# A change to a kernel

A Trainium2 kernel in raw Bass. Each change is traced through the code before it is run; then its result is given, and at the end why.

## The inputs

From the reference program:

~~~python
kernel_name = 'mk_metaformer_d1_conv_nhwc256_r4_212c16'
~~~

The reference program's inputs, by name, type and shape:

~~~text
x: float32 [8, 16, 16, 64]
L0_conv_w_in: float32 [64, 64]
L0_conv_b_in: float32 [64]
L0_conv_dw_kernel: float32 [3, 3, 1, 64]
L0_conv_dw_bias: float32 [64]
L0_conv_ln_gamma: float32 [64]
L0_conv_ln_beta: float32 [64]
L0_conv_w_off: float32 [64, 144]
L0_conv_b_off: float32 [144]
L0_conv_w_mask: float32 [64, 72]
L0_conv_b_mask: float32 [72]
L0_conv_w_out: float32 [64, 64]
L0_conv_b_out: float32 [64]
L0_ffn_Wr: float32 [64, 8]
L0_ffn_br: float32 [8]
L0_ffn_ln_g: float32 [8, 64]
L0_ffn_ln_b: float32 [8, 64]
L0_ffn_W1: float32 [8, 64, 256]
L0_ffn_b1: float32 [8, 256]
L0_ffn_W2: float32 [8, 256, 64]
L0_ffn_b2: float32 [8, 64]
~~~

## The kernel

This version passes the check below. Parts that the changes do not touch are left out, as marked.

~~~python
from contextlib import ExitStack
import concourse.bass as bass
from concourse import mybir
F32 = mybir.dt.float32
F16 = mybir.dt.float16
ALU = mybir.AluOpType
ACT = mybir.ActivationFunctionType
AX = mybir.AxisListType
P = 128
B, H, W, C = 8, 16, 16, 64
G, K2 = 8, 9
GC = C // G
Q = G // 2
S = G * K2
TILES = B * H * W // P
TP = 4
CHUNKS = TILES // TP
NT = TP * P
HW = H * W
CELLS, LOC = 4, 5
KC = H * CELLS
NV = GC * 2 * LOC
# ... lines 23 to 27 left out
QC = C // 2
E, HID = 8, 256
HC = HID // P
HR = 4
WR = 4
W_SCALE = 2.0 ** 8
V_SCALE = 2.0 ** 6
Z_SCALE = 2.0 ** 8
W1_SCALE = 2.0 ** 6
TAP_SCALE = 2.0 ** 6
NR = 97
# ... lines 39 to 59 left out
DVE_AT = [dict(DVE_BODY) for _ in range(CHUNKS)]
POOL_AT = [dict(POOL_BODY) for _ in range(CHUNKS)]
STEPS = [n / 2 for n in range(2 * NP)]
FIRST = -(-6 * TP // PB)
def units_done(j, n):
    ahead = sum(n > at for at in PE_AT[j]["table"]) if j + 1 < CHUNKS else 0
# ... lines 66 to 71 stand in the diff
_at = 0
for _name, _n in (("ident", P), ("ubase", S), ("vbase", 2 * S), ("pix", H), ("loc", LOC), ("thr", CELLS - 1),
                  ("before", E * E), ("mhalf", 4)):
# ... lines 75 to 77 left out
def build(nc, x, affine, taps, biases, vectors, W1, b1, W2, b2, table, out):
    x_d = x.rearrange("b h w c -> (b h w) c").rearrange("(t p) c -> p t c", p=P)
    out_d = out.rearrange("b h w c -> (b h w) c").rearrange("(t p) c -> p t c", p=P)
    with ExitStack() as ctx:
        def sb(name, shape, dtype=F32):
            return ctx.enter_context(nc.sbuf_tensor(name, shape, dtype))
        def bank(name, banks=1):
# ... lines 85 to 88 left out
        x_tok = sb("x_tok", [P, TILES, C])
        aff = sb("aff", [C + 1, 2 * C + 3 * S + E])
        w_in_s = aff[0:C, 0:C]
        w_out_s = aff[:, C:2 * C]
# ... lines 93 to 110 left out
        b_r = sb("b_r", [P, E])
# ... lines 112 to 118 left out
        w2_s = sb("w2_s", [P, E * HC, C])
        b2_col = sb("b2_col", [P, E // 2])
        ident = const[:, CI["ident"][0]:CI["ident"][1]]
        mhalf = const[:, CI["mhalf"][0]:CI["mhalf"][1]]
        before = const[:, CI["before"][0]:CI["before"][1]]
# ... lines 124 to 157 left out
        py = sb("py", [P, TP * S])
# ... lines 159 to 184 left out
        samp = sb("samp", [P, TP + 1, G, GC])
        samp_t = sb("samp_t", [C + 1, NT])
        x2 = sb("x2", [P, TP, C])
        out_s = x_tok
        y_st = sb("y_st", [P, TP, 6])
        y_mv = sb("y_mv", [P, TP, 2])
        y_ve = sb("y_ve", [P, 2, TP])
        y_r = sb("y_r", [P, 2, TP])
        y_s = sb("y_s", [P, TP])
        zn = sb("zn", [P, TP + 1, C])
        zn_both = sb("zn_both", [P, NT], F16)
        zn_high = sb("zn_high", [NR, NT], F16)
        lg = sb("lg", [P, TP, E])
        lmax = sb("lmax", [P, TP])
        le = sb("le", [P, TP, E])
        lx = sb("lx", [P, TP, E])
        cmp_gt = sb("cmp_gt", [P, TP, E, E])
        cmp_eq = sb("cmp_eq", [P, TP, E, E])
        rank = sb("rank", [P, TP, E])
        rank_eq = sb("rank_eq", [P, TP, E])
        top = sb("top", [P, TP, E])
        ptop = sb("ptop", [P, TP, E])
        psm = sb("psm", [P, TP])
        prs = sb("prs", [P, TP])
        wexp = sb("wexp", [P, TP, E])
# ... lines 210 to 213 left out
        y_sb = sb("y_sb", [P, E // 2, 2 * P])
        yb = sb("yb", [P, 2, E, C])
        ysum = sb("ysum", [P, 2, C])
# ... lines 217 to 225 stand in the diff
        s_x_rest = sem("s_x_rest")
        s_tab = sem("s_tab")
# ... lines 228 to 242 left out
        s_znl = sem("s_znl")
        s_chain = sem("s_chain")
# ... lines 245 to 247 left out
        s_xpad = sem("s_xpad")
# ... lines 249 to 256 left out
        s_y_ve = sem("s_y_ve")
        s_y_r = sem("s_y_r")
# ... lines 259 to 282 left out
        s_samp = sem("s_samp")
        s_sT = sem("s_sT")
        s_st = sem("s_st")
        s_proj = sem("s_proj")
        s_x2 = sem("s_x2")
        s_zn = sem("s_zn")
        s_znT = sem("s_znT")
        s_znt = sem("s_znt")
# ... lines 291 to 293 left out
        s_b2 = sem("s_b2")
        s_lg = sem("s_lg")
        s_lg_rd = sem("s_lg_rd")
        s_le = sem("s_le")
        s_lx = sem("s_lx")
        s_h = sem("s_h")
        s_ht = sem("s_ht")
        s_y_mm = sem("s_y_mm")
        s_ysb = sem("s_ysb")
        s_yt = sem("s_yt")
        s_y_rd = sem("s_y_rd")
        s_out = sem("s_out")
        s_st_out = sem("s_st_out")
# ... lines 307 to 309 left out
        def _(sp):
            sp.dma_start(x_tok[:, 0:TP, :], x_d[:, 0:TP, :]).then_inc(s_x, 16)
            sp.dma_start(const[:], table).then_inc(s_tab, 16)
            sp.dma_start(aff[:], affine).then_inc(s_wa, 16)
            sp.dma_start(rows_in[0:K2, :], taps.rearrange("o (k c) -> (o k) c", k=K2)).then_inc(s_wa, 16)
            sp.dma_start(rows_in[K2:K2 + 2, :], biases.rearrange("o (n c) -> (o n) c", n=2)).then_inc(s_wa, 16)
            sp.dma_start(bias_raw[:], biases[:, 0:C]).then_inc(s_wa, 16)
            sp.dma_start(vec[:], vectors).then_inc(s_wa, 16)
            sp.dma_start(x_tok[:, TP:TILES, :], x_d[:, TP:TILES, :]).then_inc(s_x_rest, 16)
            sp.dma_start(w1_raw, W1).then_inc(s_wd, 16)
            sp.dma_start(bias_1, b1).then_inc(s_wd, 16)
# ... lines 321 to 330 stand in the diff
            def then(ins):
                steps[0] += 1
                ins.then_inc(s_tree, 1)
                pool.wait_ge(s_tree, steps[0])
            def input_rstd(a):
                pool.wait_ge(s_x_ve, a + 1)
                pool.tensor_tensor(x_rstd[:], x_ve[:], mhalf, ALU.pow).then_inc(s_x_rstd, 1)
# ... lines 338 to 346 stand in the diff
                then(pool.tensor_tensor(p[:, 0:3, :], p[:, 0:3, :], p[:, 3:6, :], ALU.add))
                then(pool.tensor_tensor(p[:, 0, :], p[:, 0, :], p[:, 1, :], ALU.add))
                pool.tensor_tensor(p[:, 5, :], p[:, 0, :], p[:, 2, :], ALU.add).then_inc(s_tap, 1)
            def combine(d, i):
                pool.wait_ge(s_y_rd, 2 * d + i + 1)
                then(pool.tensor_tensor(yb[:, :, 0:4, :], yb[:, :, 0:4, :], yb[:, :, 4:8, :], ALU.add))
                then(pool.tensor_tensor(yb[:, :, 0:2, :], yb[:, :, 0:2, :], yb[:, :, 2:4, :], ALU.add))
                then(pool.tensor_tensor(yb[:, :, 0, :], yb[:, :, 0, :], yb[:, :, 1, :], ALU.add))
                pool.tensor_tensor(out_s[:, d * TP + 2 * i:d * TP + 2 * i + 2, :], yb[:, :, 0, :], x2[:, 2 * i:2 * i + 2, :],
                                   ALU.add).then_inc(s_out, 1)
# ... lines 357 to 385 left out
            for j in range(CHUNKS):
                has_d, at = j > 0, POOL_AT[j]
                for n in STEPS:
# ... lines 389 to 393 left out
                    if has_d and n == at["inner_rstd"]:
                        inner_rstd(j - 1)
                    if j + 2 < CHUNKS and n == at["input_rstd"]:
                        input_rstd(j + 2)
# ... lines 398 to 404 stand in the diff
            def mark(ins):
                chain[0] += 1
                ins.then_inc(s_chain, 1)
                return chain[0]
            def link(ins):
                dve.wait_ge(s_chain, mark(ins))
            seen = {}
            def selections():
# ... lines 413 to 434 left out
                link(dve.scalar_tensor_tensor(coef_hi[:], sel_row[:], sel_col[:, 1:2], sel_u[:], ALU.mult, ALU.add))
                dve.tensor_scalar(coef_hi[:], coef_hi[:], sel_col[:, 3:4], None, ALU.add).then_inc(s_selc, 1)
            def selection_rows():
                dve.wait_ge(s_selc, 1)
                for sel, coef in ((sel_hi, coef_hi), (sel_lo, coef_lo)):
# ... lines 440 to 454 stand in the diff
            def input_stats(a):
                moments(x_st, x_mv, x_tok[:, a * TP:(a + 1) * TP, :])
# ... lines 457 to 462 left out
            def input_low(a):
# ... lines 464 to 467 left out
                dve.tensor_copy(xpad[:, 2, :, 1:H + 1, 0:W - 1], xpad[:, 1, :, 1:H + 1, 1:W]).then_inc(s_xpad, 1)
# ... lines 469 to 510 left out
            def clamps(a):
                logit = taps_of(a)[1]
                dve.wait_ge(s_chain, seen["pos"])
                n_pyc = mark(dve.tensor_scalar(pyc[:], py[:], 0.0, float(H - 1), ALU.max, ALU.min))
                dve.wait_ge(s_chain, seen["mx"])
# ... lines 516 to 520 left out
                dve.wait_ge(s_chain, n_pyc)
# ... lines 522 to 535 left out
            def rows(a):
                dve.wait_ge(s_chain, seen["y0"])
                n_fr = mark(dve.tensor_tensor(by_q(fr), by_q(pyc), row(F_Y0), ALU.subtract))
                seen["csq"] = mark(dve.tensor_tensor(by_q(csq), row(F_CELL), row(F_CELL), ALU.mult))
                dve.wait_ge(s_chain, n_fr)
                seen["frq"] = mark(dve.tensor_scalar(frq[:], fr[:], FINE, -0.5, ALU.mult, ALU.add))
            def fractions(a):
                seen["ysq"] = mark(dve.tensor_tensor(by_q(ysq), row(F_Y0), row(F_Y0), ALU.mult))
                dve.wait_ge(s_chain, seen["frq"])
                n_f = mark(dve.tensor_scalar(row(F_FR), by_q(frq), ROUND, -ROUND, ALU.add, ALU.add))
                dve.wait_ge(s_chain, n_f)
                seen["wf"] = mark(dve.scalar_tensor_tensor(by_q(wf), row(F_Y0), 0.5, row(F_FR), ALU.add, ALU.mult))
            def products(a):
                dve.scalar_tensor_tensor(row(F_LOW), by_q(fr), FINE, row(F_FR), ALU.mult, ALU.subtract)
                dve.wait_ge(s_chain, seen["wf"])
                n_wh = mark(dve.tensor_copy(row(F_WH), by_q(wf)))
                dve.wait_ge(s_chain, max(seen["csq"], seen["ysq"]))
                dve.tensor_tensor(row(F_SQ), by_q(ysq), by_q(csq), ALU.add)
                dve.wait_ge(s_chain, n_wh)
# ... lines 555 to 559 left out
            def columns(a):
                dve.wait_ge(s_chain, seen["uloc"])
                dve.tensor_tensor(dl[:], uloc[:].unsqueeze(2).to_broadcast([P, TP * S, LOC]),
                                  loc.to_broadcast([P, TP * S, LOC]), ALU.subtract).then_inc(s_dl, 1)
            def tap_weights(a):
                dve.wait_ge(s_ex, a + 1)
                dve.wait_ge(s_chain, seen["edge"])
# ... lines 567 to 573 left out
            def column_weights(a):
                dve.wait_ge(s_chain, seen["mask"])
# ... lines 576 to 578 left out
                dve.tensor_tensor(wx[a % 2][:].rearrange("p n t (g l) -> p t n g l", g=2),
                                  dl[:].rearrange("p (t n g) l -> p t n g l", t=TP, g=2),
                                  mask[:].rearrange("p (t n g) -> p t n g", t=TP, g=2).unsqueeze(4)
                                  .to_broadcast([P, TP, NP, 2, LOC]), ALU.mult).then_inc(s_wx, 1)
            def weigh(j, m):
                dve.wait_ge(s_ga, FILLS * j + m + 1)
                q, f = m // FQ, m % FQ
                if f == 0 and (j > 0 or q >= 2):
                    dve.wait_ge(s_samp, Q * j + q - 1)
                dve.tensor_tensor(
# ... lines 589 to 592 left out
                    .unsqueeze(2).to_broadcast([P, PB, GC, 2 * LOC]), ALU.mult).then_inc(s_ga_rd, 1)
            def lane_sum(j, q, half):
                if half == 0:
                    dve.wait_ge(s_tap, Q * j + q + 1)
                    dve.wait_ge(s_ga_rd, FILLS * j + FQ * (q + 1))
                    if q == 0 and j > 0:
                        dve.wait_ge(s_sT, j)
                for t in range(2 * half, 2 * half + 2):
# ... lines 601 to 607 stand in the diff
                dve.wait_ge(s_lnb_ps, q + 1)
                dve.tensor_tensor(bias_1[:, n], m_ps[1][C:C + 1, :], bias_1[:, n], ALU.add).then_inc(s_bias, 1)
            def keep_b2():
                dve.wait_ge(s_b2p, 1)
                dve.tensor_copy(b2_col[:], m_ps[0][:, 0:E // 2]).then_inc(s_b2, 1)
            def scale_w1():
                dve.wait_ge(s_lnb_ps, HR)
                for e in range(E):
                    ins = dve.tensor_scalar(w1_raw[:, e * HID:(e + 1) * HID], w1_raw[:, e * HID:(e + 1) * HID],
                                            lng_t[:, e:e + 1], W1_SCALE, ALU.mult, ALU.mult)
                ins.then_inc(s_w1s, 1)
            def low_w1():
                dve.wait_ge(s_w1h, 3)
                dve.wait_ge(s_bias, HR)
# ... lines 622 to 692 stand in the diff
                for n in STEPS:
                    if has_d:
                        for h in range(2):
                            if n == at["lane_sum"][2 * Q - 2 + h]:
                                lane_sum(j - 1, Q - 1, h)
                        if n == at["residual"]:
# ... lines 699 to 704 stand in the diff
                            route(j - 1)
                        if n == at["route"][1]:
                            compare(j - 1)
                        if n == at["route"][2]:
                            top_two(j - 1)
# ... lines 710 to 771 left out
            dve.tensor_copy(ident_h[:], ident).then_inc(s_ident, 1)
# ... lines 773 to 812 left out
            for half in range(2):
                dve.tensor_scalar(w_r_high[half * C:(half + 1) * C, :], w_r[0:C, :], W1_SCALE, None, ALU.mult).then_inc(s_wr, 1)
            dve.wait_ge(s_wr, 2)
            dve.scalar_tensor_tensor(w_r_low[0:C, :], w_r[0:C, :], W1_SCALE, w_r_high[0:C, :],
                                     ALU.mult, ALU.subtract).then_inc(s_wr, 1)
            dve.wait_ge(s_x_rest, N_X)
            input_stats(1)
# ... lines 820 to 837 stand in the diff
                act.wait_ge(s_xnT, a + 1)
                if a > 0:
                    act.wait_ge(s_xp, a)
                act.copy(xpad[0:C, 1, :, 1:H + 1, :],
                         m_ps[0][0:C, :].rearrange("c (i y x) -> c i y x", i=2, y=H)).then_inc(s_xhi, 1)
# ... lines 843 to 860 left out
            def conv_gelu(a):
                act.wait_ge(s_x1nT, a + 1)
                act.activation(x1_t[0:C, :], m_ps[3][0:C, :], ACT.Gelu, bias=bet, scale=gam).then_inc(s_x1t, 1)
            def tap_exp(a):
                act.wait_ge(s_es, a + 1)
                act.activation(ex[:], es[:], ACT.Exp).then_inc(s_ex, 1)
            def hat_x(a):
# ... lines 868 to 870 left out
                act.activation(dl[:], dl[:], ACT.Relu, bias=1.0 / (W_SCALE * V_SCALE),
                               scale=-1.0 / (W_SCALE * V_SCALE)).then_inc(s_hx, 1)
            def table_out(a, r):
                act.wait_ge(s_zh, tables_done(a, r) + 1)
                act.copy(tab[a % 2][:, 2 * r, :], zh_ps[:]).then_inc(s_wkh, 1)
                act.wait_ge(s_zl, tables_done(a, r) + 1)
                act.copy(tab[a % 2][:, 2 * r + 1, :], zl_ps[:]).then_inc(s_wkl, 1)
            def weights_high(j, n):
                act.wait_ge(s_zh, units_done(j, n) + 1)
                if NP * j + n >= WR:
                    act.wait_ge(s_ga, fills_done(NP * j + n - WR + 1))
                act.activation(wk[n % WR][:, 0, :], zh_ps[:], ACT.Relu, scale=W_SCALE).then_inc(s_wkh, 1)
# ... lines 883 to 898 stand in the diff
                    act.wait_ge(s_y_mm, d * (2 * E) + n - HR + 1)
                act.activation(h_t[n % HR].rearrange("p a n -> p (a n)"), m_ps[n % 2], ACT.Gelu,
                               scale=1.0 / (W1_SCALE * Z_SCALE)).then_inc(s_ht, 1)
            def high_w1(n):
                if n < 2:
                    act.wait_ge(s_w1s, 1)
                    act.copy(w1_high[n * C:(n + 1) * C, :], w1_raw).then_inc(s_w1h, 1)
                else:
# ... lines 907 to 922 stand in the diff
                    if n == int(n):
                        weights_high(j, int(n))
# ... lines 925 to 968 left out
            for half in range(2):
                act.copy(dw_high[half * C:(half + 1) * C, :, :], dw_f[:]).then_inc(s_dwh, 1)
# ... lines 971 to 975 left out
            hat_x(0)
            for r in range(2):
# ... lines 978 to 997 stand in the diff
                pe.wait_ge(s_xn, a + 1)
                if a == 1:
                    pe.wait_ge(s_va, 1)
                transposes(xn, m_ps[0]).then_inc(s_xnT, 1)
            def convolve(a, t):
                pe.wait_ge(s_xpad, a + 1)
                to = m_ps[2][:, t * C:(t + 1) * C]
                y0 = (t % 2) * (H // 2)
                for k in range(K2):
                    at = xpad[:, k % 3, t // 2, y0 + k // 3:y0 + k // 3 + H // 2, :].rearrange("c y x -> c (y x)")
                    pe.matmul(to, at, dw_high[:, k, :], start=(k == 0), stop=False)
                    pe.matmul(to, at, dw_low[:, k, :], start=False, stop=False)
                ins = pe.matmul(to, ones[:], bias[:], start=False, stop=True)
                if t == TP - 1:
# ... lines 1012 to 1017 stand in the diff
                pe.wait_ge(s_xql, a + 1)
                if i == 1 and a > 0:
                    pe.wait_ge(s_va, a + 1)
                for l in range(LOC):
                    here, below = ((xq[:, i, y:y + H, l - 1::CELLS] if l else xq_left[:, i, y:y + H, :])
                                   .rearrange("c y x -> c (y x)") for y in range(2))
                    for g in range(2):
                        to = image_ps(a, i)[g * KC:(g + 1) * KC, l * 3 * QC:(l + 1) * 3 * QC]
# ... lines 1026 to 1028 left out
            def conv_t(a):
                pe.wait_ge(s_x1n, a + 1)
                pe.wait_ge(s_vd, a + 1) if a > 0 else pe.wait_ge(s_xql, 1)
                transposes(x1n, m_ps[3]).then_inc(s_x1nT, 1)
# ... lines 1033 to 1059 left out
            def gather(j, n):
                pe.wait_ge(s_wkl, units_done(j, n) + 1)
                pe.wait_ge(s_wkh, units_done(j, n) + 1)
                for t in range(TP):
# ... lines 1064 to 1070 left out
                    to = ga_ps[m % 2][:, at * NV:(at + 1) * NV]
                    pe.matmul(to, w_h, high, start=True, stop=False)
                    pe.matmul(to, w_h, low, start=False, stop=False)
# ... lines 1074 to 1100 stand in the diff
                    pe.wait_ge(s_vd, 1)
                else:
                    pe.wait_ge(s_bias, q)
                for i in range(2):
                    e = 2 * q + i
                    ins = pe.matmul(m_ps[1][0:C + 1, i * HID:(i + 1) * HID], lnb_col[:, e, :],
                                    w1_raw[:, e * HID:(e + 1) * HID], start=True, stop=True)
                ins.then_inc(s_lnb_ps, 1)
            def columns_b2():
                pe.transpose(m_ps[0][:, 0:E // 2], b2_in[:], ident[0:E // 2, 0:E // 2]).then_inc(s_b2p, 1)
# ... lines 1111 to 1118 stand in the diff
                for a in range(HC):
                    c0 = e * HID + a * P
                    pe.matmul(m_ps[n % 2][:, a * 2 * P:(a + 1) * 2 * P], w1_high[:, c0:c0 + P],
                              zn_both[:, i * 2 * P:(i + 1) * 2 * P], start=True, stop=False)
                    ins = pe.matmul(m_ps[n % 2][:, a * 2 * P:(a + 1) * 2 * P], w1_low[:, c0:c0 + P],
                                    zn_high[:, i * 2 * P:(i + 1) * 2 * P], start=False, stop=True)
                ins.then_inc(s_h, 1)
            def expert_out(d, m, chunks):
                i, e = 2 * m // E, 2 * m % E
# ... lines 1128 to 1148 stand in the diff
                    if n == int(n):
                        weights_t(j, int(n))
# ... lines 1151 to 1197 left out
            pe.transpose(m_ps[1][0:C, 0:K2 + 2], rows_in[:], ident[0:K2 + 2, 0:K2 + 2]).then_inc(s_cols, 1)
# ... lines 1199 to 1202 left out
            pe.wait_ge(s_xpad, 1)
# ... lines 1204 to 1215 left out
            for j in range(CHUNKS):
                if j == 1:
                    pe.wait_ge(s_w1, 1)
# ... lines 1219 to 1235 stand in the diff
    c = lambda n: f("L0_conv_" + n)
    m = lambda n: f("L0_ffn_" + n)
# ... lines 1238 to 1285 left out
~~~

## The check

Each version is built for the chip and then run in the instruction-level simulator with its race detector on. The run must end, and the outputs must be finite and agree with the reference within bounds. A version can fail by a data race, a semaphore race, a deadlock, NaN or inf, wrong values, a read of memory that it has not written, or a refusal by the build. The simulator fills memory that was never written with NaN and refuses most reads of bytes that still belong to an earlier tile.

## Change 1, to the kernel above

~~~diff
--- before.py
+++ after.py
@@ -66,6 +66,10 @@
     return 2 + (NP + 2) * j + n + ahead
 def tables_done(a, r):
     return r if a == 0 else 2 + (NP + 2) * (a - 1) + int(PE_AT[a - 1]["table"][r]) + 1 + r
+def tiles_of(half):
+    return range(TP) if half is None else range(2 * half, 2 * half + 2)
+def tokens_of(half):
+    return slice(tiles_of(half)[0] * P, (tiles_of(half)[-1] + 1) * P)
 def fills_done(n):
     return -(-n * TP // PB)
 CI = {}
@@ -217,9 +221,20 @@
         zh_ps = bank("zh_ps")
         zl_ps = bank("zl_ps")
         ga_ps = [bank(f"ga_ps{r}") for r in range(2)]
+        z_ps = [zh_ps, zl_ps]
         m_lo = [bank(f"m_ps{r}") for r in range(2)]
         m_hi = bank("m_ps2", 2)
         m_ps = [m_lo[0][:], m_lo[1][:], m_hi[:, 0:512], m_hi[:, 512:1024]]
+        def half_ps(bank, half):
+            return m_ps[bank] if half is None else ga_ps[half][:] if bank else z_ps[half][:]
+        def projected(half):
+            return m_ps[1] if half is None else ga_ps[half][:, 2 * P - 4 * C * half:4 * P - 4 * C * half]
+        def logits(half):
+            return m_ps[1] if half is None else ga_ps[half][:, 3 * P - 2 * P * half:4 * P - 2 * P * half]
+        def outputs_ps(d, i, m):
+            return z_ps[m // 2 % 2][:] if d == CHUNKS - 1 and i == 1 else m_ps[2 + m // 2 % 2]
+        def outputs_t_ps(d, i, t):
+            return ga_ps[t][:] if d == CHUNKS - 1 and i == 0 else m_ps[2 + t]
         def image_ps(a, i):
             return m_ps[i] if a == 0 else m_ps[3]
         s_x = sem("s_x")
@@ -321,10 +336,14 @@
             sp.dma_start(w2_s[:].rearrange("p a c -> p (a c)"), W2).then_inc(s_wd, 16)
             sp.dma_start(b_r[:], affine[C:C + 1, 2 * C + 3 * S:].to_broadcast([P, E])).then_inc(s_wd, 16)
             sp.dma_start(b2_in[:], b2.rearrange("o (m r) -> (o m) r", r=2 * C)).then_inc(s_wd, 16)
-            for b in range(B):
+            for b in range(B - 2):
                 sp.wait_ge(s_out, b + 1)
                 sp.dma_start(out_d[:, 2 * b:2 * b + 2, :], out_s[:, 2 * b:2 * b + 2, :]).then_inc(s_st_out, 16)
-            sp.wait_ge(s_st_out, 16 * B)
+            for t in range(TP):
+                b = (CHUNKS - 1) * TP + t
+                sp.wait_ge(s_out, B - 2 + t + 1)
+                sp.dma_start(out_d[:, b:b + 1, :], out_s[:, b:b + 1, :]).then_inc(s_st_out, 16)
+            sp.wait_ge(s_st_out, 16 * (B - 2 + TP))
         @block.gpsimd
         def _(pool):
             steps = [0]
@@ -338,9 +357,11 @@
             def conv_rstd(a):
                 pool.wait_ge(s_c_ve, a + 1)
                 pool.tensor_tensor(c_rstd[:], c_ve[:], mhalf, ALU.pow).then_inc(s_c_rstd, 1)
-            def inner_rstd(d):
-                pool.wait_ge(s_y_ve, d + 1)
-                pool.tensor_tensor(y_r[:], y_ve[:], mhalf.unsqueeze(1).to_broadcast([P, 2, TP]), ALU.pow).then_inc(s_y_r, 1)
+            def inner_rstd(d, half=None):
+                t = slice(tiles_of(half)[0], tiles_of(half)[-1] + 1)
+                pool.wait_ge(s_y_ve, d + 1 + (half or 0))
+                pool.tensor_tensor(y_r[:, :, t], y_ve[:, :, t], mhalf[:, t].unsqueeze(1).to_broadcast([P, 2, t.stop - t.start]),
+                                   ALU.pow).then_inc(s_y_r, 1)
             def tap_tree(j, q):
                 pool.wait_ge(s_ga_rd, FILLS * j + FQ * q + FIRST)
                 p = prod[q % 2]
@@ -398,7 +419,9 @@
                     for i in range(2):
                         if has_d and n == at["combine"][i]:
                             combine(j - 1, i)
-            inner_rstd(CHUNKS - 1)
+            inner_rstd(CHUNKS - 1, 0)
+            pool.wait_ge(s_zn, CHUNKS)
+            inner_rstd(CHUNKS - 1, 1)
         @block.vector
         def _(dve):
             chain = [0]
@@ -440,15 +463,17 @@
                     ins = dve.tensor_tensor(sel[:], sel_own[:].unsqueeze(2).to_broadcast([P, FW, KC]),
                                             coef[:].unsqueeze(1).to_broadcast([P, FW, KC]), ALU.mult)
                 ins.then_inc(s_sel, 1)
-            def moments(st, mv, src):
-                for t in range(TP):
+            def of(half):
+                return slice(tiles_of(half)[0], tiles_of(half)[-1] + 1)
+            def moments(st, mv, src, half=None):
+                for t in tiles_of(half):
                     ins = dve.bn_stats(st[:, t, :], src[:, t, :])
                 link(ins)
-                for t in range(TP):
+                for t in tiles_of(half):
                     ins = dve.bn_aggr(mv[:, t, :], st[:, t, :])
                 link(ins)
-            def normalise(dst, src, mv, rstd, done):
-                for t in range(TP):
+            def normalise(dst, src, mv, rstd, done, half=None):
+                for t in tiles_of(half):
                     ins = dve.tensor_scalar(dst[:, t, :], src[:, t, :], mv[:, t, 0:1], rstd[:, t:t + 1],
                                             ALU.subtract, ALU.mult)
                 ins.then_inc(done, 1)
@@ -601,7 +626,7 @@
                     ins = dve.tensor_reduce(samp[:, t, 2 * q:2 * q + 2, :],
                                             prod[q % 2][:, 5:K2, t * NV:(t + 1) * NV]
                                             .rearrange("p k (c g l) -> p g c k l", c=GC, g=2), axis=AX.XY, op=ALU.add)
-                if half == 1:
+                if half == 1 or (j == CHUNKS - 1 and q == Q - 1):
                     ins.then_inc(s_samp, 1)
             def add_bias_1(q):
                 n = slice(q * 512, (q + 1) * 512)
@@ -622,71 +647,103 @@
                 dve.tensor_tensor(w1_low[0:C, :], w1_raw, w1_high[0:C, :], ALU.subtract)
                 dve.scalar_tensor_tensor(w1_low[NR - 1:NR, :], bias_1, W1_SCALE, w1_low[C:C + 1, :],
                                          ALU.mult, ALU.subtract).then_inc(s_w1, 1)
-            def residual(d):
-                dve.wait_ge(s_proj, d + 1)
+            def residual(d, half=None):
+                t = of(half)
+                dve.wait_ge(s_proj, d + 1 + (half or 0))
                 if d > 0:
                     dve.wait_ge(s_out, 2 * d)
-                link(dve.tensor_tensor(x2[:], m_ps[1][:, 0:TP * C].rearrange("p (t c) -> p t c", c=C),
-                                       x_tok[:, d * TP:(d + 1) * TP, :], ALU.add))
-                moments(y_st, y_mv, x2)
-                dve.tensor_scalar(y_ve[:, 0, :], y_mv[:, :, 1], 1.0 + 1e-5, 1e-5 ** 2, ALU.mult, ALU.add)
-                dve.tensor_scalar(y_ve[:, 1, :], y_mv[:, :, 1], 1e-5, None, ALU.add).then_inc(s_y_ve, 1)
-            def inner_norm(d):
-                dve.wait_ge(s_y_r, d + 1)
-                normalise(zn, x2, y_mv, y_r[:, 0, :], s_zn)
-                dve.wait_ge(s_y_ve, d + 1)
-                link(dve.scalar_tensor_tensor(y_s[:], y_ve[:, 0, :], 1.0 / (Z_SCALE * W1_SCALE), y_r[:, 0, :], ALU.mult, ALU.mult))
-                link(dve.tensor_tensor(y_s[:], y_s[:], y_r[:, 1, :], ALU.mult))
-            def zn_low(d):
-                dve.wait_ge(s_znt, d + 1)
-                dve.scalar_tensor_tensor(zn_both[C:P, :], m_ps[0][0:C, :], Z_SCALE, zn_both[0:C, :],
+                link(dve.tensor_tensor(x2[:, t, :], projected(half)[:, 0:TP * C].rearrange("p (t c) -> p t c", c=C)[:, t, :],
+                                       x_tok[:, d * TP + t.start:d * TP + t.stop, :], ALU.add))
+                moments(y_st, y_mv, x2, half)
+                dve.tensor_scalar(y_ve[:, 0, t], y_mv[:, t, 1], 1.0 + 1e-5, 1e-5 ** 2, ALU.mult, ALU.add)
+                dve.tensor_scalar(y_ve[:, 1, t], y_mv[:, t, 1], 1e-5, None, ALU.add).then_inc(s_y_ve, 1)
+            def inner_norm(d, half=None):
+                t = of(half)
+                dve.wait_ge(s_y_r, d + 1 + (half or 0))
+                normalise(zn, x2, y_mv, y_r[:, 0, :], s_zn, half)
+            def logit_scale(d, half=None):
+                t = of(half)
+                dve.wait_ge(s_y_ve, d + 1 + (half or 0))
+                link(dve.scalar_tensor_tensor(y_s[:, t], y_ve[:, 0, t], 1.0 / (Z_SCALE * W1_SCALE), y_r[:, 0, t],
+                                              ALU.mult, ALU.mult))
+                seen["y_s"] = mark(dve.tensor_tensor(y_s[:, t], y_s[:, t], y_r[:, 1, t], ALU.mult))
+            def zn_low(d, half=None):
+                n = tokens_of(half)
+                dve.wait_ge(s_znt, d + 1 + (half or 0))
+                dve.scalar_tensor_tensor(zn_both[C:P, n], half_ps(0, half)[0:C, n], Z_SCALE, zn_both[0:C, n],
                                          ALU.mult, ALU.subtract).then_inc(s_znl, 1)
-            def route(d):
-                dve.wait_ge(s_lg, d + 1)
+            def route(d, half=None):
+                t = of(half)
+                n = t.stop - t.start
+                dve.wait_ge(s_lg, d + 1 + (half or 0))
+                dve.wait_ge(s_chain, seen["y_s"])
                 if d == 0:
                     dve.wait_ge(s_wd, N_WD)
-                dve.tensor_tensor(lg[:], m_ps[1][:, 0:TP * E].rearrange("p (t e) -> p t e", e=E),
-                                  y_s[:].unsqueeze(2).to_broadcast([P, TP, E]), ALU.mult).then_inc(s_lg_rd, 1)
-                dve.wait_ge(s_lg_rd, d + 1)
-                link(dve.tensor_tensor(lg[:], lg[:], b_r[:].unsqueeze(1).to_broadcast([P, TP, E]), ALU.add))
-                link(dve.tensor_reduce(lmax[:], lg[:], axis=AX.X, op=ALU.max))
-                dve.tensor_tensor(le[:], lg[:], lmax[:].unsqueeze(2).to_broadcast([P, TP, E]),
+                dve.tensor_tensor(lg[:, t, :], logits(half)[:, 0:TP * E].rearrange("p (t e) -> p t e", e=E)[:, t, :],
+                                  y_s[:, t].unsqueeze(2).to_broadcast([P, n, E]), ALU.mult).then_inc(s_lg_rd, 1)
+                dve.wait_ge(s_lg_rd, d + 1 + (half or 0))
+                link(dve.tensor_tensor(lg[:, t, :], lg[:, t, :], b_r[:].unsqueeze(1).to_broadcast([P, n, E]), ALU.add))
+                link(dve.tensor_reduce(lmax[:, t], lg[:, t, :], axis=AX.X, op=ALU.max))
+                dve.tensor_tensor(le[:, t, :], lg[:, t, :], lmax[:, t].unsqueeze(2).to_broadcast([P, n, E]),
                                   ALU.subtract).then_inc(s_le, 1)
-            def compare(d):
-                for t in range(TP):
+            def compare(d, half=None):
+                for t in tiles_of(half):
                     other = lg[:, t, :].unsqueeze(1).to_broadcast([P, E, E])
                     own = lg[:, t, :].unsqueeze(2).to_broadcast([P, E, E])
                     dve.tensor_tensor(cmp_gt[:, t, :, :], other, own, ALU.is_gt)
                     ins = dve.tensor_tensor(cmp_eq[:, t, :, :], other, own, ALU.is_equal)
                 seen["cmp"] = mark(ins)
-            def top_two(d):
+            def top_two(d, half=None):
+                t = of(half)
                 dve.wait_ge(s_chain, seen["cmp"])
-                link(dve.tensor_tensor(cmp_eq[:].rearrange("p t i j -> p t (i j)"), cmp_eq[:].rearrange("p t i j -> p t (i j)"),
-                                       before.unsqueeze(1).to_broadcast([P, TP, E * E]), ALU.mult))
-                dve.tensor_reduce(rank[:], cmp_gt[:], axis=AX.X, op=ALU.add)
-                link(dve.tensor_reduce(rank_eq[:], cmp_eq[:], axis=AX.X, op=ALU.add))
-                link(dve.tensor_tensor(rank[:], rank[:], rank_eq[:], ALU.add))
-                link(dve.tensor_scalar(top[:], rank[:], 2.0, None, ALU.is_lt))
-            def expert_weights(d):
-                dve.wait_ge(s_lx, d + 1)
-                link(dve.tensor_tensor(ptop[:], lx[:], top[:], ALU.mult))
-                link(dve.tensor_reduce(psm[:], ptop[:], axis=AX.X, op=ALU.add))
-                link(dve.reciprocal(prs[:], psm[:]))
-                link(dve.tensor_tensor(wexp[:], ptop[:], prs[:].unsqueeze(2).to_broadcast([P, TP, E]), ALU.mult))
+                link(dve.tensor_tensor(cmp_eq[:, t, :, :].rearrange("p t i j -> p t (i j)"),
+                                       cmp_eq[:, t, :, :].rearrange("p t i j -> p t (i j)"),
+                                       before.unsqueeze(1).to_broadcast([P, t.stop - t.start, E * E]), ALU.mult))
+                dve.tensor_reduce(rank[:, t, :], cmp_gt[:, t, :, :], axis=AX.X, op=ALU.add)
+                link(dve.tensor_reduce(rank_eq[:, t, :], cmp_eq[:, t, :, :], axis=AX.X, op=ALU.add))
+                link(dve.tensor_tensor(rank[:, t, :], rank[:, t, :], rank_eq[:, t, :], ALU.add))
+                seen["top"] = mark(dve.tensor_scalar(top[:, t, :], rank[:, t, :], 2.0, None, ALU.is_lt))
+            def expert_weights(d, half=None):
+                t = of(half)
+                dve.wait_ge(s_lx, d + 1 + (half or 0))
+                dve.wait_ge(s_chain, seen["top"])
+                link(dve.tensor_tensor(ptop[:, t, :], lx[:, t, :], top[:, t, :], ALU.mult))
+                link(dve.tensor_reduce(psm[:, t], ptop[:, t, :], axis=AX.X, op=ALU.add))
+                link(dve.reciprocal(prs[:, t], psm[:, t]))
+                seen["wexp"] = mark(dve.tensor_tensor(wexp[:, t, :], ptop[:, t, :],
+                                                      prs[:, t].unsqueeze(2).to_broadcast([P, t.stop - t.start, E]), ALU.mult))
             def outputs_in(d, i):
                 dve.wait_ge(s_yt, 2 * d + i + 1)
+                dve.wait_ge(s_chain, seen["wexp"])
                 if i == 1 or d > 0:
                     dve.wait_ge(s_out, 2 * d + i)
                 for t in range(2):
                     ins = dve.tensor_tensor(yb[:, t, :, :], m_ps[2 + t].rearrange("p (e c) -> p e c", c=C),
                                             wexp[:, 2 * i + t, :].unsqueeze(2).to_broadcast([P, E, C]), ALU.mult)
                 ins.then_inc(s_y_rd, 1)
-            def combine_last(i):
+            def outputs_last(i):
                 d = CHUNKS - 1
-                dve.wait_ge(s_y_rd, 2 * d + i + 1)
-                link(dve.tensor_reduce(ysum[:], yb[:].rearrange("p t e c -> p t c e"), axis=AX.X, op=ALU.add))
-                dve.tensor_tensor(out_s[:, d * TP + 2 * i:d * TP + 2 * i + 2, :], ysum[:], x2[:, 2 * i:2 * i + 2, :],
-                                  ALU.add).then_inc(s_out, 1)
+                n_a, n_b, n_c, n_d = ([0, 0] for _ in range(4))
+                dve.wait_ge(s_chain, seen["wexp"])
+                if i == 0:
+                    dve.wait_ge(s_out, 2 * d)
+                for t in range(2):
+                    dve.wait_ge(s_yt, 2 * d + 2 * i + t + 1)
+                    n_a[t] = mark(dve.tensor_tensor(yb[:, t, :, :], outputs_t_ps(d, i, t).rearrange("p (e c) -> p e c", c=C),
+                                                    wexp[:, 2 * i + t, :].unsqueeze(2).to_broadcast([P, E, C]), ALU.mult))
+                for t in range(2):
+                    dve.wait_ge(s_chain, n_a[t])
+                    n_b[t] = mark(dve.tensor_tensor(yb[:, t, 0:4, :], yb[:, t, 0:4, :], yb[:, t, 4:8, :], ALU.add))
+                for t in range(2):
+                    dve.wait_ge(s_chain, n_b[t])
+                    n_c[t] = mark(dve.tensor_tensor(yb[:, t, 0:2, :], yb[:, t, 0:2, :], yb[:, t, 2:4, :], ALU.add))
+                for t in range(2):
+                    dve.wait_ge(s_chain, n_c[t])
+                    n_d[t] = mark(dve.tensor_tensor(ysum[:, t, :], yb[:, t, 0, :], yb[:, t, 1, :], ALU.add))
+                for t in range(2):
+                    dve.wait_ge(s_chain, n_d[t])
+                    dve.tensor_tensor(out_s[:, d * TP + 2 * i + t, :], ysum[:, t, :], x2[:, 2 * i + t, :],
+                                      ALU.add).then_inc(s_out, 1)
             def body(j, has_a, has_d):
                 dve.wait_ge(s_wx, j + 1)
                 at = DVE_AT[j]
@@ -699,6 +756,7 @@
                             residual(j - 1)
                         if n == at["inner_norm"]:
                             inner_norm(j - 1)
+                            logit_scale(j - 1)
                         if n == at["zn_low"]:
                             zn_low(j - 1)
                         if n == at["route"][0]:
@@ -820,18 +878,25 @@
             input_norm(1)
             for j in range(CHUNKS):
                 body(j, j + 1 < CHUNKS, j > 0)
-            for h in range(2):
-                lane_sum(CHUNKS - 1, Q - 1, h)
-            residual(CHUNKS - 1)
-            inner_norm(CHUNKS - 1)
-            zn_low(CHUNKS - 1)
-            route(CHUNKS - 1)
-            compare(CHUNKS - 1)
-            top_two(CHUNKS - 1)
-            expert_weights(CHUNKS - 1)
+            for half in range(2):
+                lane_sum(CHUNKS - 1, Q - 1, half)
+            for half in range(2):
+                residual(CHUNKS - 1, half)
+            for half in range(2):
+                inner_norm(CHUNKS - 1, half)
+            for half in range(2):
+                logit_scale(CHUNKS - 1, half)
+            for half in range(2):
+                zn_low(CHUNKS - 1, half)
+            for half in range(2):
+                route(CHUNKS - 1, half)
+            for half in range(2):
+                compare(CHUNKS - 1, half)
+                top_two(CHUNKS - 1, half)
+            for half in range(2):
+                expert_weights(CHUNKS - 1, half)
             for i in range(2):
-                outputs_in(CHUNKS - 1, i)
-                combine_last(i)
+                outputs_last(i)
         @block.scalar
         def _(act):
             def pad_image(a):
@@ -883,16 +948,19 @@
             def weights_low(j, n):
                 act.wait_ge(s_zl, units_done(j, n) + 1)
                 act.activation(wk[n % WR][:, 1, :], zl_ps[:], ACT.Relu, scale=W_SCALE).then_inc(s_wkl, 1)
-            def samples_out(d):
-                act.wait_ge(s_sT, d + 1)
-                act.copy(samp_t[0:C, :], m_ps[1][0:C, :]).then_inc(s_st, 1)
-            def zn_out(d):
-                act.wait_ge(s_znT, d + 1)
-                act.activation(zn_high[0:C, :], m_ps[0][0:C, :], ACT.Copy, scale=Z_SCALE)
-                act.activation(zn_both[0:C, :], m_ps[0][0:C, :], ACT.Copy, scale=Z_SCALE).then_inc(s_znt, 1)
-            def router_exp(d):
-                act.wait_ge(s_le, d + 1)
-                act.activation(lx[:], le[:], ACT.Exp).then_inc(s_lx, 1)
+            def samples_out(d, half=None):
+                n = tokens_of(half)
+                act.wait_ge(s_sT, d + 1 + (half or 0))
+                act.copy(samp_t[0:C, n], half_ps(1, half)[0:C, n]).then_inc(s_st, 1)
+            def zn_out(d, half=None):
+                n = tokens_of(half)
+                act.wait_ge(s_znT, d + 1 + (half or 0))
+                act.activation(zn_high[0:C, n], half_ps(0, half)[0:C, n], ACT.Copy, scale=Z_SCALE)
+                act.activation(zn_both[0:C, n], half_ps(0, half)[0:C, n], ACT.Copy, scale=Z_SCALE).then_inc(s_znt, 1)
+            def router_exp(d, half=None):
+                t = slice(tiles_of(half)[0], tiles_of(half)[-1] + 1)
+                act.wait_ge(s_le, d + 1 + (half or 0))
+                act.activation(lx[:, t, :], le[:, t, :], ACT.Exp).then_inc(s_lx, 1)
             def hidden(d, n):
                 act.wait_ge(s_h, d * (2 * E) + n + 1)
                 if n >= HR or d > 0:
@@ -907,16 +975,17 @@
                     act.wait_ge(s_bias, HR)
                     act.wait_ge(s_zero, 3)
                     act.activation(w1_low[C:C + 1, :], bias_1, ACT.Copy, scale=W1_SCALE).then_inc(s_w1h, 1)
-            def outputs_out(d, i):
-                act.wait_ge(s_y_mm, d * (2 * E) + (i + 1) * E)
-                if i == 1 or d > 0:
-                    act.wait_ge(s_yt, 2 * d + i)
-                if i == 0 and d == 0:
-                    act.wait_ge(s_b2, 1)
-                for m in range(E // 2):
-                    ins = act.activation(y_sb[:, m, :], m_ps[2 + m // 2][:, (m % 2) * 2 * P:(m % 2 + 1) * 2 * P],
+            def outputs_out(d, i, pairs=range(E // 2)):
+                for m in pairs:
+                    act.wait_ge(s_y_mm, d * (2 * E) + i * E + E // 2 * (m // 2 + 1))
+                    if m == 0 and (i == 1 or d > 0):
+                        act.wait_ge(s_yt, 2 * d + i * (2 if d == CHUNKS - 1 else 1))
+                    if m == 0 and i == 0 and d == 0:
+                        act.wait_ge(s_b2, 1)
+                    ins = act.activation(y_sb[:, m, :], outputs_ps(d, i, m)[:, (m % 2) * 2 * P:(m % 2 + 1) * 2 * P],
                                          ACT.Identity, bias=b2_col[:, m:m + 1])
-                ins.then_inc(s_ysb, 1)
+                if m == E // 2 - 1:
+                    ins.then_inc(s_ysb, 1)
             def body(j, has_a, has_d):
                 at = ACT_AT[j]
                 for n in STEPS:
@@ -978,20 +1047,29 @@
                 table_out(0, r)
             for j in range(CHUNKS):
                 body(j, j + 1 < CHUNKS, j > 0)
-            samples_out(CHUNKS - 1)
-            zn_out(CHUNKS - 1)
-            router_exp(CHUNKS - 1)
+            for half in range(2):
+                samples_out(CHUNKS - 1, half)
+            for half in range(2):
+                zn_out(CHUNKS - 1, half)
             for n in range(2 * E):
-                if n == E:
+                if n == E - 2:
+                    for half in range(2):
+                        router_exp(CHUNKS - 1, half)
+                if n == E + 3:
                     outputs_out(CHUNKS - 1, 0)
+                if n == 2 * E - 1:
+                    outputs_out(CHUNKS - 1, 1, range(2))
                 hidden(CHUNKS - 1, n)
-            outputs_out(CHUNKS - 1, 1)
+            outputs_out(CHUNKS - 1, 1, range(2, 4))
         @block.tensor
         def _(pe):
             pe.wait_ge(s_tab, N_TAB)
             pe.wait_ge(s_wa, N_WA)
-            def transposes(src, dst):
-                for t in range(TP):
+            def transposes(src, dst, half=None):
+                for t in tiles_of(half):
+                    if half is not None:
+                        ins = pe.transpose(dst[0:C, t * P:(t + 1) * P], src[:, t, :], ident)
+                        continue
                     ins = pe.transpose(dst[:, t * P:(t + 1) * P], src[:, t:t + 2, :].rearrange("p t c -> p (t c)"), ident)
                 return ins
             def input_t(a):
@@ -1012,6 +1090,7 @@
                     ins.then_inc(s_conv, 1)
             def project(a):
                 image = xpad[:, 1, :, 1:H + 1, :]
+                pe.wait_ge(s_xpad, a + 1)
                 pe.matmul(m_ps[3][0:C, :], w_in_high[:], image, start=True, stop=False)
                 pe.matmul(m_ps[3][0:C, :], w_in_low[:], image, start=False, stop=True).then_inc(s_xp, 1)
             def image_t(a, i):
@@ -1074,27 +1153,27 @@
                     ins = pe.matmul(to, w_l, step, start=False, stop=True)
                     if at == PB - 1:
                         ins.then_inc(s_ga, 1)
-            def samples_t(d):
-                pe.wait_ge(s_samp, Q * (d + 1))
-                transposes(samp[:].rearrange("p t g c -> p t (g c)"), m_ps[1]).then_inc(s_sT, 1)
-            def project_out(d):
-                pe.wait_ge(s_st, d + 1)
-                for t in range(TP):
-                    ins = pe.matmul(m_ps[1][:, t * C:(t + 1) * C], samp_t[:, t * P:(t + 1) * P], w_out_s,
+            def samples_t(d, half=None):
+                pe.wait_ge(s_samp, Q * (d + 1) + (half or 0))
+                transposes(samp[:].rearrange("p t g c -> p t (g c)"), half_ps(1, half), half).then_inc(s_sT, 1)
+            def project_out(d, half=None):
+                pe.wait_ge(s_st, d + 1 + (half or 0))
+                for t in tiles_of(half):
+                    ins = pe.matmul(projected(half)[:, t * C:(t + 1) * C], samp_t[:, t * P:(t + 1) * P], w_out_s,
                                     start=True, stop=True)
                 ins.then_inc(s_proj, 1)
-            def router(d):
-                pe.wait_ge(s_znl, d + 1)
+            def router(d, half=None):
+                pe.wait_ge(s_znl, d + 1 + (half or 0))
                 if d == 0:
                     pe.wait_ge(s_wr, 3)
-                for t in range(TP):
-                    to = m_ps[1][:, t * E:(t + 1) * E]
+                for t in tiles_of(half):
+                    to = logits(half)[:, t * E:(t + 1) * E]
                     pe.matmul(to, zn_both[:, t * P:(t + 1) * P], w_r_high[:], start=True, stop=False)
                     ins = pe.matmul(to, zn_both[:, t * P:(t + 1) * P], w_r_low[:], start=False, stop=True)
                 ins.then_inc(s_lg, 1)
-            def experts_t(d):
-                pe.wait_ge(s_zn, d + 1)
-                transposes(zn, m_ps[0]).then_inc(s_znT, 1)
+            def experts_t(d, half=None):
+                pe.wait_ge(s_zn, d + 1 + (half or 0))
+                transposes(zn, half_ps(0, half), half).then_inc(s_znT, 1)
             def bias_product(q):
                 if q == 0:
                     pe.wait_ge(s_wd, N_WD)
@@ -1111,8 +1190,10 @@
             def expert_in(d, n):
                 if n == 0:
                     pe.wait_ge(s_znl, d + 1)
-                if n == 1:
+                if n == 1 and d < CHUNKS - 1:
                     pe.wait_ge(s_lg_rd, d + 1)
+                if n == E and d == CHUNKS - 1:
+                    pe.wait_ge(s_znl, d + 2)
                 if n >= 2:
                     pe.wait_ge(s_ht, d * (2 * E) + n - 1)
                 i, e = n // E, n % E
@@ -1128,21 +1209,24 @@
                 pe.wait_ge(s_ht, d * (2 * E) + 2 * m + 2)
                 if m == 0:
                     pe.wait_ge(s_es, chunks)
-                if 2 * m == E:
+                if 2 * m == E and d < CHUNKS - 1:
                     pe.wait_ge(s_y_rd, 2 * d + 1)
                 c0 = (e // 2 % 2) * 2 * P
                 for a in range(HC):
                     for r in range(2):
-                        ins = pe.matmul(m_ps[2 + e // 4][r * C:(r + 1) * C, c0:c0 + 2 * P], w2_s[:, (e + r) * HC + a, :],
+                        ins = pe.matmul(outputs_ps(d, i, m)[r * C:(r + 1) * C, c0:c0 + 2 * P], w2_s[:, (e + r) * HC + a, :],
                                         h_t[(2 * m + r) % HR][:, a, :], start=(a == 0), stop=(a == HC - 1))
                         if a == HC - 1:
                             ins.then_inc(s_y_mm, 1)
             def outputs_t(d, i):
                 pe.wait_ge(s_ysb, 2 * d + i + 1)
+                if i == 0 and d == CHUNKS - 1:
+                    pe.wait_ge(s_lg_rd, d + 2)
                 for t in range(2):
                     for e in range(E // 2):
-                        ins = pe.transpose(m_ps[2 + t][:, e * P:(e + 1) * P], y_sb[:, e, t * P:(t + 1) * P], ident)
-                ins.then_inc(s_yt, 1)
+                        ins = pe.transpose(outputs_t_ps(d, i, t)[:, e * P:(e + 1) * P], y_sb[:, e, t * P:(t + 1) * P], ident)
+                    if t == 1 or d == CHUNKS - 1:
+                        ins.then_inc(s_yt, 1)
             def body(j, has_a, has_d):
                 at = PE_AT[j]
                 for n in STEPS:
@@ -1219,17 +1303,22 @@
                     pe.wait_ge(s_zero, 3)
                 body(j, j + 1 < CHUNKS, j > 0)
             gather(CHUNKS - 1, NP - 1)
-            samples_t(CHUNKS - 1)
-            project_out(CHUNKS - 1)
-            experts_t(CHUNKS - 1)
-            router(CHUNKS - 1)
-            for i in range(2):
-                for n in range(E):
-                    expert_in(CHUNKS - 1, i * E + n)
-                    if n in (3, 5, 7):
-                        expert_out(CHUNKS - 1, (i * E + n - 3) // 2, CHUNKS)
-                expert_out(CHUNKS - 1, (i * E + E - 2) // 2, CHUNKS)
-                outputs_t(CHUNKS - 1, i)
+            for half in range(2):
+                samples_t(CHUNKS - 1, half)
+                project_out(CHUNKS - 1, half)
+            for half in range(2):
+                experts_t(CHUNKS - 1, half)
+            router(CHUNKS - 1, 0)
+            for n in range(2 * E):
+                expert_in(CHUNKS - 1, n)
+                if n == 1:
+                    router(CHUNKS - 1, 1)
+                if n % 2 == 1 and n > 1:
+                    expert_out(CHUNKS - 1, (n - 3) // 2, CHUNKS)
+                if n == 12:
+                    outputs_t(CHUNKS - 1, 0)
+            expert_out(CHUNKS - 1, E - 1, CHUNKS)
+            outputs_t(CHUNKS - 1, 1)
 def layout(inputs):
     import numpy as np
     f = lambda n: np.ascontiguousarray(inputs[n])
~~~

### Trace

1. Hunks in order.
- Helpers `tiles_of`, `tokens_of`: half 0 is tiles 0-1 and tokens 0:256, half 1 is tiles 2-3 and tokens 256:512, None is everything.
- PSUM helpers: the last chunk's sample transposes, projections and logits move to `ga_ps`, the zn transposes to `zh_ps`/`zl_ps`, and i=1 expert outputs to `zh_ps`/`zl_ps`. The transposed i=0 outputs go to `ga_ps`.
- SP: the last four tiles are stored singly.
- Pool: `inner_rstd` by halves, with a wait on `s_zn`.
- DVE: every tail function by halves; `logit_scale` is split off; `outputs_last` replaces `outputs_in` + `combine_last`; `seen` keys replace some links.
- ACT: halves, and per-pair waits in `outputs_out`.
- PE: halves, `project` gains a wait, and the tail is reordered.

2. Columns, with P=128, C=64, E=8. Sample transposes of half 0 fill `ga_ps[0]` 0:256; `projected(0)` is 256:512, of which 256:384 is used; `logits(0)` is 384:512, of which 384:400 is used. Half 1 transposes into `ga_ps[1]` 256:512; `projected(1)` is 0:256, of which 128:256 is used; `logits(1)` starts at 128 and uses 144:160. That last range overlaps projected data. Is it read first? `router(3,1)` waits `s_znl` 5, which follows `residual(3,1)` through zn. The read is finished. Width 512 exists: `bank` takes no width, only a name and a bank count, and with a count of 2 it gives `m_hi`, sliced into `0:512` and `512:1024`.

3. Samples. CHUNKS=4, Q=4. `lane_sum(3,3,0)` raises `s_samp` to 16 and half 1 to 17; `samples_t` waits 16 and 17. Does PE read tiles that DVE still writes? With `half` set the transpose takes `src[:, t, :]` alone, so half 0 reads tiles 0-1 while DVE writes 2-3. Could `ga_ps` still be read by `weigh`? `lane_sum` half 0 waits `s_ga_rd` for all fills before it raises `s_samp`. `project_out(3,0)` waits `s_st` 4, so ACT has left `ga_ps[0]` before PE writes it again. Half 1 uses the other bank.

4. Residual and statistics. `s_proj` 4, 5; `s_y_ve` 4, 5. DVE order is residual 0, residual 1, norm 0, norm 1. Pool does rstd 0, then waits `s_zn` 4, then rstd 1. Can that hang? `s_zn` holds 3 from earlier chunks, `inner_norm(3,0)` needs only `s_y_r` 4 and makes it 4, then Pool makes `s_y_r` 5 for `inner_norm(3,1)`. No cycle. Pool's overwrite of `y_r` follows `logit_scale(2)` on DVE, since `s_y_ve` 4 comes later in its FIFO.

5. zn. `experts_t(3,0)` writes `zh_ps`, half 1 `zl_ps`. The preceding `gather(3, NP-1)` waits `s_wkh` and `s_wkl` of its unit, the last one, so ACT has left both banks. ACT reads `zh_ps`, then DVE reads it after `s_znt` 4 while ACT may be on `zl_ps`; the banks differ. The Trainium skill's PSUM page calls two engines in one bank and quadrant a collision, so the bank split matters here, and it holds.

6. Expert input. `expert_in(3,0)` waits `s_znl` 4 and writes `m_ps[0]`. The removed wait at n=1 protected logits in `m_ps[1]`; the last chunk's logits sit in `ga_ps`, so nothing there needs it. Older readers of `m_ps[0]` and `m_ps[1]` are `hidden(2,14)` and `hidden(2,15)`, covered by `expert_out(2,7)` waiting `s_ht` 48. At n=8 `s_znl` 5 covers tokens 256:512.

7. PE/ACT tail by hand, d=3, base 48.
- `expert_out` m=0 runs at n=3, m=3 at n=9, m=4 at 11, m=5 at 13, m=6 at 15, m=7 after.
- ACT before `hidden(6)`: `router_exp` needs `s_le` 5, from `route(3,1)`, from `router(3,1)` at PE n=1, which precedes any `s_ht` wait of this chunk.
- ACT before `hidden(11)`: `outputs_out(3,0)` needs `s_y_mm` 52 and 56; m=3 at n=9 gives 56, and its `s_ht` need is 56, from `hidden(7)`.
- PE n=12: `expert_in` needs `s_ht` 59 (`hidden(10)`), then `outputs_t(3,0)` needs `s_ysb` 7, raised before `hidden(11)`.
- PE n=13 needs `s_ht` 60, from `hidden(11)`, whose `s_h` 60 came from n=11.
- ACT before `hidden(15)`: `s_y_mm` 60 from m=5, and `s_yt` 6+2=8 from both tiles of `outputs_t(3,0)`.
- `hidden(15)` needs `s_h` 64, from `expert_in(15)`, needing `s_ht` 62. Then m=7 needs 64, the last pairs need `s_y_mm` 64, and `outputs_t(3,1)` needs `s_ysb` 8.
The chain ends.

8. Output banks. i=0 writes `m_ps[2]`, `m_ps[3]`. Who last read them? `outputs_in(2,1)`; the residual's wait `s_out` 6 follows `s_y_rd` 6, and PE waits `s_zn` 4 later than that. i=1 uses `zh_ps` for m=4,5 and `zl_ps` for 6,7; `outputs_ps` gives the same in `outputs_out` for its m 0..3. Their zn readers ended by `s_znl` 5, waited on at n=1. Hence dropping the `s_y_rd` wait at m=4 leaves no hazard. `outputs_t(3,0)` overwrites logits in `ga_ps` after `s_lg_rd` 5. `outputs_t(3,1)` reuses `m_ps[2:4]` after ACT has copied them.

9. Accumulation bits. In `expert_out` the two open groups have rows 0:64 and 64:128, thus different quadrants, which the Trainium skill's PSUM page calls independent. Router groups close before the next starts in the bank.

10. For earlier chunks, `outputs_out` reads `m_ps[2]` at `s_y_mm` +4 while PE may write `m_ps[3]`. Different banks. The next overwrite comes after `s_ysb`, raised only at m=3.

11. `outputs_last`. `s_yt` becomes 7, 8, 9, 10, matching `2 * d + 2 * i + t + 1`. `yb` was Pool's until `s_out` 6, which is waited on. Each tree level waits its own mark; 8, 4, 2, 1 slots sum correctly. `wexp` waits the later half's mark. `s_out` runs 7..10, SP waits 7..10 for tiles 12..15, and the final total is 16*10.

12. Added wait in `project`: `s_xpad` a+1 comes from `input_low(a)`, which writes the rows that `project(a)` multiplies. Could this hang? The wait names data already consumed there; the printed ACT wait is on `s_xp` a, the previous project. The rest of `input_low` is left out.

13. Key order: `seen["y_s"]`, `["top"]` and `["wexp"]` are set in the tail before use; in the body `logit_scale` precedes `route`. Slices such as `mhalf[:, t]` broadcast to [P,2,2] legally. DVE takes one PSUM operand each time.

14. Weighing. No fault was found. The riskiest access is the i=1 expert output into `zh_ps`/`zl_ps` without `s_y_rd`; `pe.wait_ge(s_znl, d + 1 + (half or 0))` in `router(3,1)` closes it. The forecast is a pass, with residual doubt on the left-out lines.

Verdict before the run: it passes the check (chance of passing: 88 in 100).

### Result

The version passed the check.

## Why change 1 passed

A near version failed with a data race:

~~~text
PsumBankConflict: PSUM bank conflict (core 0): Activation READ(m_ps2) and the earlier PE WRITE(m_ps2) both use PSUM bank 7, partitions 0-31, and nothing orders them: the earlier instruction is PE instruction #1525 and engine Activation is only synchronized with PE instructions through #1510.
Prior Instruction I-4563 :  PE Matmult out=[dt.float32@m_ps2_set+768:[[1024, 64], [1, 256]]] in=[dt.float32@h_all_set+1280:[[2048, 128], [1, 256]], dt.float32@w2_s_set+832:[[1024, 128], [1, 64]]] start_tensor_calc=False stop_tensor_calc=True tile_size=(128, 64) tile_position=(0, 0)  update:S[s_y_mm]++1
[cut]
~~~

From that version to this one:

~~~diff
--- before.py
+++ after.py
@@ -978,5 +978,5 @@
             def outputs_out(d, i, pairs=range(E // 2)):
                 for m in pairs:
-                    act.wait_ge(s_y_mm, d * (2 * E) + i * E + 2 * m + 2)
+                    act.wait_ge(s_y_mm, d * (2 * E) + i * E + E // 2 * (m // 2 + 1))
                     if m == 0 and (i == 1 or d > 0):
                         act.wait_ge(s_yt, 2 * d + i * (2 if d == CHUNKS - 1 else 1))
@@ -1091,4 +1091,5 @@
             def project(a):
                 image = xpad[:, 1, :, 1:H + 1, :]
+                pe.wait_ge(s_xpad, a + 1)
                 pe.matmul(m_ps[3][0:C, :], w_in_high[:], image, start=True, stop=False)
                 pe.matmul(m_ps[3][0:C, :], w_in_low[:], image, start=False, stop=True).then_inc(s_xp, 1)
~~~

The easiest place to break is `outputs_out`. Before the change one wait, `d * (2 * E) + (i + 1) * E`, let all eight matmul increments arrive before ACT read anything. Now ACT waits per pair m while PE is still running `expert_out`. Pairs 0 and 1 share one PSUM bank, 2 and 3 the next (`m // 2 % 2`), and each `expert_out` adds 2 to `s_y_mm`.

`E // 2 * (m // 2 + 1)` gives offsets 4, 4, 8, 8: ACT reads a bank only when both pairs in it are written. The near version's `2 * m + 2` gave 2, 4, 6, 8, so pair 2 could be read while pair 3 was being written at other columns of that bank.

The message fits. The PE write is `m_ps2_set+768`, columns 256:512 of `m_ps[3]`, and `w2_s_set+832` is block 13, expert 6 with a=1, hence local pair 3. The ACT read is likely pair 2; its operands are cut. The rule is bank by quadrant, not address: the message names bank 7, partitions 0-31, and the Trainium skill's PSUM page says that different columns of one bank still collide.

On a chip. No chip run of this version is shown, and a pass in the simulator leaves that open.

The trace in hindsight. The forecast was right. Step 10 decided it: the wait of +4 lets ACT read `m_ps[2]` while PE writes only `m_ps[3]`, and step 7 gives the matching 52, 56, 60 and 64 for the last chunk. Recounted, these hold: 48 plus 4, 8, 12, 16. 

Step 12 rested on left-out lines: the printed end of `input_low` writes `xpad[:, 2, ...]`, while `project` reads `xpad[:, 1, ...]`. The pass settles in the simulator its doubt about a hang.

To carry over. When one wait for a whole batch of PSUM results is split into waits per piece, check that each count covers every write into the bank being read, not just the columns being read.
